# A change to a kernel

A Trainium2 kernel in raw Bass. Each change is traced through the code before it is run; then its result is given, and at the end why.

## The inputs

From the reference program:

~~~python
kernel_name = 'mk_early_fusion_d2_tok_img1024_r4_3ce176'
~~~

The reference program's inputs, by name, type and shape:

~~~text
x: float32 [8, 64, 256, 4]
txt: float32 [8, 32, 256]
L0_tok_Wq_w: float32 [64, 64]
L0_tok_Wq_b: float32 [64]
L0_tok_Wk_w: float32 [64, 64]
L0_tok_Wk_b: float32 [64]
L0_tok_Wv_w: float32 [64, 64]
L0_tok_Wv_b: float32 [64]
L0_tok_w_bias: float32 [256, 256]
L0_tok_out_w: float32 [256, 256]
L0_tok_out_b: float32 [256]
L0_tok_ln_g: float32 [256]
L0_tok_ln_b: float32 [256]
L0_tok_local_mask: bool [256, 256]
L0_attn_W_Q: float32 [512, 256]
L0_attn_W_K: float32 [512, 256]
L0_attn_W_V: float32 [512, 256]
L0_attn_W_g_w: float32 [512, 256]
L0_attn_W_g_b: float32 [512]
L0_attn_W_O: float32 [256, 512]
L0_attn_decay_log: float32 [8]
L0_ffn_weight: float32 [256, 256]
L1_attn_w_qkv: float32 [768, 256]
L1_attn_w_conv1: float32 [256]
L1_ffn_gate_w: float32 [8, 256]
L1_ffn_W1: float32 [8, 384, 256]
L1_ffn_W2: float32 [8, 256, 192]
L1_ffn_Ws1: float32 [768, 256]
L1_ffn_Ws2: float32 [256, 384]
~~~

## The kernel

This version passes the check below. Parts that the changes do not touch are left out, as marked.

~~~python
# ... lines 1 to 3 stand in the diff
F32 = mybir.dt.float32
F32R = mybir.dt.float32r
BF16 = mybir.dt.bfloat16
U8 = mybir.dt.uint8
U32 = mybir.dt.uint32
ALU = mybir.AluOpType
ACT = mybir.ActivationFunctionType
AX = mybir.AxisListType
P = 128
B, F, L, H0 = 8, 64, 256, 4
TXT = 32
D = 256
T = L + TXT
NT = 3
TP = NT * P
ROWS = (P, P, TXT)
NQ = P // TXT
NI = B * T // P
NGR = NI // NT
HA, DK = 8, 64
QR = P // (HA // 2)
DA = HA * DK
E, HE, HS = 8, 192, 384
NJ = E + HS // HE
# ... lines 28 to 31 left out
FC = D // P
WIDTHS = (T, T - P, 2 * TXT)
SCORE_COLS = sum(WIDTHS)
# ... lines 35 to 38 left out
class Steps:
    def __init__(self, eng, sem, start):
        self.eng, self.sem, self.n = eng, sem, start
    def __call__(self, ins):
        self.n = self.n + 1
        ins.then_inc(self.sem, 1)
# ... lines 45 to 58 left out
def token_mixer(nc, g, ins):
    with ExitStack() as ctx:
        def sb(name, shape, dt=F32):
            return ctx.enter_context(nc.sbuf_tensor(name, shape, dt))
        def sem(name):
            return ctx.enter_context(nc.semaphore(name))
        ps = g["ps"]
        hres = g["hres"]
        ident, gam = g["ident"], g["gam"]
# ... lines 68 to 110 left out
        y_done = sem("a_y_done")
# ... lines 112 to 324 left out
        def _(pool):
# ... lines 326 to 356 left out
            for h in range(HA):
                pool.wait_ge(decay_set, h + 1)
                nc.gpsimd.affine_select(out=g["decay"][:, h, 0:T], in_=g["decay"][:, h, 0:T],
                                        compare_op=ALU.is_ge, fill=0.0, base=0, pattern=[[1, T]],
                                        channel_multiplier=-1).then_inc(pool_done, 1)
                pool.wait_ge(pool_done, 2 + 3 * h + 1)
                nc.gpsimd.tensor_copy(g["decay"][:, h, T:T + P + TXT],
                                      g["decay"][:, h, 0:P + TXT]).then_inc(pool_done, 1)
                nc.gpsimd.tensor_copy(g["decay"][:, h, SCORE_COLS - TXT:SCORE_COLS],
                                      g["decay"][:, h, 0:TXT]).then_inc(pool_done, 1)
# ... lines 367 to 378 left out
def setup(nc, g):
    with ExitStack() as ctx:
        zeroed = ctx.enter_context(nc.semaphore("zeroed"))
        block = ctx.enter_context(nc.Block())
        @block.gpsimd
        def _(pool):
            nc.gpsimd.memset(g["mhalf"][:], -0.5)
            nc.gpsimd.memset(g["ident"][:], 0.0).then_inc(zeroed, 1)
            pool.wait_ge(zeroed, 1)
            nc.gpsimd.affine_select(out=g["ident"][:], in_=g["ident"][:], compare_op=ALU.not_equal,
                                    fill=1.0, base=0, pattern=[[-1, P]],
                                    channel_multiplier=1).then_inc(g["ident_ready"], 1)
def norm_stats(nc, step, tiles, stats, mv, ve, tick, var_done, nmu=None):
    for t, tile in enumerate(tiles):
        last = nc.vector.bn_stats(stats[:, t, :], tile)
# ... lines 394 to 396 left out
        last = nc.vector.bn_aggr(mv[:, t, :], stats[:, t, :])
# ... lines 398 to 401 left out
def text_rows(b):
    return slice(TXT * (b % NQ), TXT * (b % NQ) + TXT)
# ... lines 404 to 409 left out
def attention_and_ffn(nc, g, ins):
    with ExitStack() as ctx:
        def sb(name, shape, dt=F32):
            return ctx.enter_context(nc.sbuf_tensor(name, shape, dt))
        def sem(name):
            return ctx.enter_context(nc.semaphore(name))
        ps, hres, ident = g["ps"], g["hres"], g["ident"]
        wa_hi, wa_lo = g["wa_hi"], g["wa_lo"]
        x3, mine, agr, ags = g["x3"], g["mine"], g["agr"], g["ags"]
        NP = HA // 2
        NG = 3 * NP // 2
        AW = SCORE_COLS
# ... lines 422 to 428 left out
        warm = sb("b_warm", [P, 1])
        xn = sb("b_xn", [P, 2, D])
# ... lines 431 to 443 stand in the diff
        y_lo = sb("b_y_lo", [P, NP, L], F32R)
        y_hi_text = sb("b_y_hi_text", [P, NP, P], F32R)
# ... lines 446 to 468 left out
        xsc = sb("c_xsc", [P, NT])
        xinv = sb("c_xinv", [P, NT])
# ... lines 471 to 483 stand in the diff
        tern = qi[:, 0:FC, :]
        wabs = sb("b_wabs", [P, FC])
# ... lines 486 to 492 left out
        tables_done = sem("b_tables_done")
# ... lines 494 to 512 left out
        spread_done = sem("b_spread_done")
# ... lines 514 to 517 left out
        y_done = sem("b_y_done")
# ... lines 519 to 571 left out
        def bank(j):
            return 4 * (j % 2)
        def unit(u):
            return [2 * u, 2 * u + 1] + ([text_tile(u)] if ends(u) else [])
# ... lines 576 to 579 left out
        def of_unit(t, n):
            return t[:, 0:n * D].rearrange("p (c r) -> p c r", c=FC)
# ... lines 582 to 587 stand in the diff
        def _(sp):
            for j in range(NP):
                sp.dma_start(bg[:, j:j + 1], g["W_g_b"].rearrange("(j p a) -> j p a", p=P, a=1)[j]
                             ).then_inc(bias_in, 16)
            for n, t in (("ffn_w", wf), ("hadamard", hraw), ("Wq1", wq1)):
                sp.dma_start(t, ins[n].rearrange("(c p) n -> p c n", p=P)).then_inc(w_in, 16)
            for c in range(FC):
                sp.dma_start(w1c[:, c:c + 1], ins["w_conv1"].rearrange("(c p a) -> c p a", p=P, a=1)[c]
                             ).then_inc(w_in, 16)
# ... lines 597 to 602 stand in the diff
            nc.tensor.transpose(ps[:, 7, 0:P], pick[:], ident[:]).then_inc(tables_done, 1)
            def turn_x(b):
# ... lines 605 to 607 left out
                q = text_rows(b)
                for fc in range(FC):
                    for t in range(2):
                        nc.tensor.transpose(ps[:, fc, t * P:(t + 1) * P], xn[:, t, fc * P:(fc + 1) * P], ident[:])
                    if starts(b):
                        nc.tensor.transpose(ps[:, fc, T:T + P], xn_text[:, fc * P:(fc + 1) * P], ident[:])
                    mm = nc.tensor.transpose(ps[:, fc, L:T], xn_text[q, fc * P:(fc + 1) * P], ident[q, q])
                mm.then_inc(x_turned, 1)
            def pair(b, i):
                for k in range(2):
                    block = (NP + 2 * i if i < 2 else 2 * i - NP if i < NP else 2 * i + NP) + k
                    cols = slice(block * P, (block + 1) * P)
# ... lines 620 to 623 left out
            def value_rows(b, tiles):
                cols = slice(2 * DA, 3 * DA)
                for t in tiles:
                    rows = slice(t * P, t * P + P) if t < 2 else slice(T, T + P)
# ... lines 628 to 664 left out
            def spread_out(b):
                pe.wait_ge(gate_read, 2 * (b + 1))
                for half in range(2):
                    pe.wait_ge(rd_done, 2 * b + half + 1)
                    cols = slice(half * T // 2, (half + 1) * T // 2)
                    for j in (0, 2, 3):
# ... lines 671 to 673 left out
                        if half and j:
                            mm.then_inc(spread_done, 1)
# ... lines 676 to 772 left out
            def ternary(u):
                pe.wait_ge(qt_done, u + 1)
                n = len(unit(u))
# ... lines 776 to 781 left out
            def agent_sums(u):
                pe.wait_ge(ag_done, u + 1)
# ... lines 784 to 790 stand in the diff
                    scores(b, 1)
                    values(b, 0)
# ... lines 793 to 829 left out
        def _(act):
            act.wait_ge(tables_done, 1)
            nc.scalar.copy(spread[:], ps[:, 7, 0:P]).then_inc(tables_done, 1)
            act.wait_ge(bias_in, 16 * NP)
            def norm(b):
                act.wait_ge(rstd_done, 2 * b + 2)
                ge(act, x_turned, b)
                for t in range(NT if starts(b) else 2):
                    last = nc.scalar.activation(xn[:, t, :] if t < 2 else xn_text[:],
                                                hres[:, 2 * b + t if t < 2 else text_tile(b), :], ACT.Identity,
                                                bias=shift[:, t, :], scale=rstd[:, t, :])
# ... lines 841 to 951 left out
        def _(dve):
# ... lines 953 to 974 left out
            def take(b, j):
# ... lines 976 to 978 left out
                nc.vector.tensor_tensor(yt[:, j, :], ps[:, 6 + j % 2, 0:T], sg[:, j, :], ALU.mult
                                        ).then_inc(y_done, 1)
            def split_y(b):
# ... lines 982 to 984 left out
                nc.vector.tensor_tensor(y_lo[:], yt[:, :, 0:L], y_hi[:].bitcast(F32), ALU.subtract).then_inc(y_lo_done, 1)
# ... lines 986 to 1005 left out
            def split_x(b):
                dve.wait_ge(hi_done, b + 1)
                nc.vector.tensor_tensor(x_lo[:, b % 2, :, 0:width(b)], ps[:, 0:2, 0:width(b)],
                                        x_hi[:, b % 2, :, 0:width(b)].bitcast(F32), ALU.subtract).then_inc(lo_done, 1)
            def invert(b):
# ... lines 1011 to 1014 left out
                for half in range(2):
                    cols = slice(half * T // 2, (half + 1) * T // 2)
                    nc.vector.reciprocal(rd[:, cols], rd[:, cols]).then_inc(rd_done, 1)
            def divide(b):
                dve.wait_ge(gate_read, 2 * (b + 1))
                dve.wait_ge(spread_done, 3 * b + 2)
                nc.vector.tensor_tensor(sg[:, 3, :], ps[:, 7, 0:T], sg[:, 3, :], ALU.mult).then_inc(sg_done, 1)
                dve.wait_ge(spread_done, 3 * b + 3)
# ... lines 1023 to 1026 left out
            def residual(b):
                dve.wait_ge(wo_done, wo_count(b) + 2)
                for t in range(2):
                    r = hres[:, 2 * b + t, :]
                    ins = nc.vector.tensor_tensor(r, ps[:, 6, t * D:t * D + D], r, ALU.add)
                ins.then_inc(res_done, 1)
# ... lines 1033 to 1035 left out
                nc.vector.tensor_tensor(r, ps[:, 2, 0:D], r, ALU.add).then_inc(res_done, 1)
            def ffn_weights():
                dve.wait_ge(w_in, 16 * (3 + FC))
                dve.wait_ge(pool_prep, 1)
                nc.vector.memset(roundc[:], ROUND)
                step = Steps(dve, prep, 0)
                nc.vector.tensor_copy(identb[:], ident[:])
                step(nc.vector.tensor_reduce(wabs[:], wf, AX.X, ALU.add, apply_absolute_value=True))
                step(nc.vector.tensor_scalar(wsc[:], wabs[:], 1.0 / D, 1e-5, ALU.mult, ALU.max))
                for s, f in enumerate((0.5, -0.5)):
                    last = nc.vector.tensor_scalar(wlim[:, :, s], wsc[:], f, None, ALU.mult)
                step(last)
# ... lines 1048 to 1050 left out
                for c in range(FC):
                    last = nc.vector.scalar_tensor_tensor(out=tern[:, c, :], in0=wf[:, c, :], scalar=wlim[:, c, 0:1],
                                                          in1=tneg[:, c, :], op0=ALU.is_gt, op1=ALU.subtract)
# ... lines 1054 to 1073 left out
            def split_unit(u):
                dve.wait_ge(f_hi_done, u + 1)
                n = len(unit(u))
                nc.vector.tensor_tensor(of_unit(f_lo, n), turned_rows(n), of_unit(f_hi, n).bitcast(F32),
                                        ALU.subtract).then_inc(f_lo_done, 1)
            def scale(u):
# ... lines 1080 to 1084 left out
                nc.vector.reciprocal(xinv[:, 0:n], xsc[:, 0:n]).then_inc(inv_done, 1)
            def quantise(u):
# ... lines 1087 to 1090 left out
                nc.vector.tensor_scalar(qi[:, 0:n], qm[:, 0:n], ROUND, None, ALU.subtract).then_inc(q_done, 1)
# ... lines 1092 to 1099 left out
            def agent_norm_sums(u):
# ... lines 1101 to 1103 left out
                norm_stats(nc, step, [hres[:, i, :] for i in unit(u)], stats3, mv3, ve3, tick, var3_done,
                           nmu3[:, 0:len(unit(u))])
            def agents(u):
                dve.wait_ge(x3_done, u + 1)
                for t, i in enumerate(unit(u)):
                    last = nc.vector.tensor_tensor_reduce(junk[:, t, :], x3[:, i, :], ub[:], 1.0, 0.0,
                                                          ALU.mult, ALU.add, agr[:, i:i + 1])
                last.then_inc(agr_done, 1)
                dve.wait_ge(agr_done, u + 1)
                if u == 0:
# ... lines 1114 to 1120 stand in the diff
                u, n = b - 1, b + 1
                if is_batch(b):
# ... lines 1123 to 1173 left out
        def _(pool):
# ... lines 1175 to 1192 left out
            def agent_root(u):
                n = len(unit(u))
                pool.wait_ge(var3_done, u + 1)
                ge(pool, x3_done, u)
                powers(rstd3, ve3, n).then_inc(rstd3_done, 1)
                pool.wait_ge(rstd3_done, 2 * u + 1)
# ... lines 1199 to 1204 stand in the diff
                for b in range(B):
                    nc.gpsimd.memset(mine[:, 2 * b:2 * b + 2, b:b + 1], 1.0)
                nc.gpsimd.affine_select(out=text, in_=text, compare_op=ALU.is_ge, fill=0.0, base=0,
                                        pattern=[[P, NI - 2 * B], [-TXT, B]], channel_multiplier=1).then_inc(mine_set, 1)
                pool.wait_ge(mine_set, 2)
                nc.gpsimd.affine_select(out=text, in_=text, compare_op=ALU.is_ge, fill=0.0, base=TXT - 1,
                                        pattern=[[-P, NI - 2 * B], [TXT, B]], channel_multiplier=-1).then_inc(mine_set, 1)
            nc.gpsimd.memset(ones, 1.0).then_inc(pool_prep, 1)
            for b in steps:
# ... lines 1214 to 1220 left out
                if is_batch(n):
                    pool.wait_ge(phi_done, NP * n + 3)
                    for j in range(NP // 2):
                        pool.wait_ge(z_done, NP * n + j + 1)
                        nc.gpsimd.tensor_tensor(z[:, j, :], z[:, j, :], qk[:, j, 0:T], ALU.mult).then_inc(qz_done, 1)
                if b == -1:
                    pool.wait_ge(tables_done, 2)
                    nc.gpsimd.tensor_copy(wo_hi[:], g["wo"][:]).then_inc(tables_done, 1)
                    pool.wait_ge(tables_done, 3)
                    nc.gpsimd.tensor_tensor(wo_lo[:], g["wo"][:], wo_hi[:].bitcast(F32), ALU.subtract
                                            ).then_inc(tables_done, 1)
                    masks()
def agent_attention(nc, g, ins):
    with ExitStack() as ctx:
        def sb(name, shape, dt=F32):
            return ctx.enter_context(nc.sbuf_tensor(name, shape, dt))
# ... lines 1237 to 1263 stand in the diff
        sel_ready = sem("e_sel_ready")
        pe_done = sem("e_pe_done")
        act_done = sem("e_act_done")
        dve_done = sem("e_dve_done")
        scored = sem("e_scored")
        spread_done = sem("e_spread_done")
        sums_read = sem("e_sums_read")
# ... lines 1271 to 1289 stand in the diff
                             ins["W2_t"][e].rearrange("(c p) n -> p c n", p=HE // 2)).then_inc(later_in, 16)
            sp.dma_start(g["ws2"][:], ins["Ws2_t"].rearrange("(c p) n -> p c n", p=P)).then_inc(later_in, 16)
# ... lines 1292 to 1409 stand in the diff
                                               ALU.mult, ALU.add, score[:, i:i + 1]).then_inc(scored, 1)
            dve.wait_ge(scored, NI)
# ... lines 1412 to 1445 stand in the diff
    with ExitStack() as ctx:
        def sb(name, shape, dt=F32):
            return ctx.enter_context(nc.sbuf_tensor(name, shape, dt))
        g["w1_hi"] = sb("w1_hi", [P, FC, NJ * 2 * HE], F32R)
        g["w1_lo"] = sb("w1_lo", [P, FC, NJ * 2 * HE], F32R)
# ... lines 1451 to 1461 stand in the diff
    n = score.shape[1]
    mx, ex, p, c, one, two, rank = bufs
    def over(t):
        return t[:].to_broadcast([P, n, E])
    step(nc.vector.tensor_reduce(mx[:, :, 0], score, AX.X, ALU.max))
    step(nc.vector.tensor_tensor(ex[:], score, over(mx), ALU.subtract))
    yield
    step(nc.vector.tensor_reduce(mx[:, :, 0], p[:], AX.X, ALU.add))
    step(nc.vector.reciprocal(mx[:, :, 0], mx[:, :, 0]))
    step(nc.vector.tensor_tensor(p[:], p[:], over(mx), ALU.mult))
# ... lines 1472 to 1480 left out
def mixture(nc, g, out):
    with ExitStack() as ctx:
        def sb(name, shape, dt=F32):
            return ctx.enter_context(nc.sbuf_tensor(name, shape, dt))
        def sem(name):
            return ctx.enter_context(nc.semaphore(name))
        ps, hres, ident = g["ps"], g["hres"], g["ident"]
        w1_hi, w1_lo, w2, ws2 = g["w1_hi"], g["w1_lo"], g["w2"], g["ws2"]
        x_rows = nc.dram_tensor("x_rows", (P * NI, D), F32, kind="Internal").ap()
        y_rows = nc.dram_tensor("y_rows", (1 + 2 * P * NI + P * NB, D), F32, kind="Internal").ap()
        NC = HS // P
        FIRST = 4
        UNITS = NC * NGR
# ... lines 1494 to 1541 stand in the diff
        spare = sb("r_spare", [P, NB])
        dst = sb("r_dst", [P, NB])
# ... lines 1544 to 1547 left out
        tiles = g["kv"][:].rearrange("p a c d -> p (a c) d")
        xg = [tiles[:, u, :] for u in range(NX)]
# ... lines 1550 to 1558 stand in the diff
        rstd_done = sem("d_rstd_done")
        xn_done = sem("d_xn_done")
# ... lines 1561 to 1587 left out
        y_done = sem("f_y_done")
# ... lines 1589 to 1596 left out
        def _(sp):
# ... lines 1598 to 1601 left out
            def fetch(i):
                rows = y_rows[1:1 + 2 * NI * P].rearrange("(k i p) f -> p i k f", k=2, p=P)
                sp.dma_start(yg[:, i % NG], rows[:, i]).then_inc(fetched[i % NG], 16)
# ... lines 1605 to 1608 left out
            for i in range(NI):
# ... lines 1610 to 1615 left out
                else:
                    for b in range((i - 2 * B) * NQ, (i - 2 * B + 1) * NQ):
                        sp.dma_start(out[b, L:T], hres[text_rows(b), i, :]).then_inc(out_stored, 16)
# ... lines 1619 to 2010 left out
        def _(pool):
# ... lines 2012 to 2015 left out
            def constants():
# ... lines 2017 to 2027 left out
                nc.gpsimd.memset(upper[:], 1.0).then_inc(const, 1)
                pool.wait_ge(const, 1)
                nc.gpsimd.affine_select(out=upper[:], in_=upper[:], compare_op=ALU.is_gt, fill=0.0, base=0,
                                        pattern=[[1, P]], channel_multiplier=-1).then_inc(const, 1)
# ... lines 2032 to 2034 left out
                nc.gpsimd.affine_select(out=join[:], in_=join[:], compare_op=ALU.not_equal, fill=float(P), base=0,
                                        pattern=[[-1, NB]], channel_multiplier=1).then_inc(const, 1)
                pool.wait_ge(const, 4)
                nc.gpsimd.affine_select(out=join[:], in_=join[:], compare_op=ALU.not_equal, fill=1.0, base=-NB,
                                        pattern=[[-1, NB]], channel_multiplier=1).then_inc(const, 1)
            def tile_part():
                pool.wait_ge(hot_done, 1)
                nc.gpsimd.tensor_tensor(val[:, :, 0, :], same[:], tile_no[:].rearrange(
                    "p k (i a) -> p (k i) a", a=1).to_broadcast([P, 2 * NI, NB]), ALU.mult).then_inc(const, 1)
# ... lines 2044 to 2061 left out
            for u in range(2):
                pool.wait_ge(x_stored[u], 16 * NGR // 2)
# ... lines 2064 to 2068 left out
def build(nc, ins, out):
    with ExitStack() as ctx:
        def sb(name, shape, dt=F32):
            return ctx.enter_context(nc.sbuf_tensor(name, shape, dt))
        g = {
            "ps": ctx.enter_context(nc.psum_tensor("ps", [P, 8, 512], F32)),
            "hres": sb("hres", [P, NI, D]),
            "ident": sb("ident", [P, P]),
            "mhalf": sb("mhalf", [P, 8]),
# ... lines 2078 to 2084 stand in the diff
            "identb": sb("identb", [P, P], BF16),
            "roundc": sb("roundc", [P, 1]),
            "ident_ready": ctx.enter_context(nc.semaphore("ident_ready")),
        }
        setup(nc, g)
        with ExitStack() as attn:
            def sba(name, shape, dt=F32):
                return attn.enter_context(nc.sbuf_tensor(name, shape, dt))
            g["wa_hi"] = sba("wa_hi", [P, FC, 4 * DA], F32R)
            g["wa_lo"] = sba("wa_lo", [P, FC, 4 * DA], F32R)
            g["gam"] = sba("gam", [P, HA])
# ... lines 2096 to 2101 left out
def kernel(**inputs):
# ... lines 2103 to 2132 left out
    ins = {n[3:]: nc.dram_tensor(n, a.shape, mybir.dt.from_np(a.dtype), kind="ExternalInput").ap()
# ... lines 2134 to 2142 left out
~~~

## The check

Each version is built for the chip and then run in the instruction-level simulator with its race detector on. The run must end, and the outputs must be finite and agree with the reference within bounds. A version can fail by a data race, a semaphore race, a deadlock, NaN or inf, wrong values, a read of memory that it has not written, or a refusal by the build. The simulator fills memory that was never written with NaN and refuses most reads of bytes that still belong to an earlier tile.

## Change 1, to the kernel above

~~~diff
--- before.py
+++ after.py
@@ -1,3 +1,4 @@
+import itertools
 from contextlib import ExitStack
 import concourse.bass as bass
 from concourse import mybir
@@ -431,13 +432,14 @@
         xn_text = sb("b_xn_text", [P, D])
         x_hi = sb("b_x_hi", [P, 2, FC, T + P], F32R)
         x_lo = sb("b_x_lo", [P, 2, FC, T + P], F32R)
-        qk = sb("b_qk", [P, 2 * NP, T])
         ex = sb("b_ex", [P, 2, 2, T])
         v = sb("b_v", [P, 2, DA])
         v_text = sb("b_v_text", [P, DA])
-        sg = sb("b_sg", [P, NP, T])
-        z = sb("b_z", [P, NP, T])
-        a = sb("b_a", [P, 2, 2, AW])
+        held = g["w1raw"][:].rearrange("p c n -> p (c n)")
+        qk = held[:, 0:2 * NP * T].rearrange("p (j t) -> p j t", j=2 * NP)
+        sg = held[:, 2 * NP * T:3 * NP * T].rearrange("p (j t) -> p j t", j=NP)
+        z = held[:, 3 * NP * T:4 * NP * T].rearrange("p (j t) -> p j t", j=NP)
+        a = held[:, 4 * NP * T:4 * NP * T + 4 * AW].rearrange("p (u r w) -> p u r w", u=2, r=2)
         rd = sb("b_rd", [P, T])
         yt = sb("b_yt", [P, NP, T])
         y_hi = sb("b_y_hi", [P, NP, L], F32R)
@@ -471,13 +473,14 @@
         qm = sb("c_qm", [P, NT, D])
         qi = sb("c_qi", [P, NT, D], BF16)
         q_t = sb("c_q_t", [P, NT * D], F32R)
-        junk = sb("c_junk", [P, NT, D])
+        junk = g["wo"][:, 0:NT, :]
         wf = f_xn[:, 0:FC, :]
         ones = f_xn[:, 2, 0:P]
         hraw = qm[:, 0:FC, :]
         wrow = qm[:, 2, :]
-        wq1 = junk[:, 0:FC, :]
-        w1b = junk[:, 2, :].rearrange("p (c r) -> p c r", c=FC)
+        spare = held[:, 4 * NP * T:4 * NP * T + 3 * D]
+        wq1 = spare[:, 0:FC * D].rearrange("p (c d) -> p c d", c=FC)
+        w1b = spare[:, FC * D:].rearrange("p (c r) -> p c r", c=FC)
         tern_t = wf
         tneg = yt[:].rearrange("p j t -> p (j t)")[:, 0:FC * D].rearrange("p (c d) -> p c d", c=FC)
         diag = yt[:].rearrange("p j t -> p (j t)")[:, FC * D:FC * D + FC * P].rearrange("p (c r) -> p c r", c=FC)
@@ -582,6 +585,7 @@
         q_turn = ps[:, 2, :].bitcast(BF16)
         def is_batch(b):
             return 0 <= b < B
+        order = [i for u in range(B) for i in unit(u)]
         steps = range(-2, B + 3)
         block = ctx.enter_context(nc.Block())
         @block.sync
@@ -597,6 +601,12 @@
             for i, n in enumerate(("Wk1_t", "Wv1", "Wv1_t")):
                 sp.dma_start(g["kv"][:, i], ins[n].rearrange("(c p) n -> p c n", p=P)).then_inc(kv_in, 16)
             sp.wait_ge(kv_in, 16 * 3)
+            sp.wait_ge(y_done, NP * B)
+            for e in range(E):
+                sp.dma_start(g["w1raw"][:, :, e * 2 * HE:(e + 1) * 2 * HE],
+                             ins["W1_t"][e].rearrange("(c p) n -> p c n", p=P)).then_inc(g["w1_in"], 16)
+            sp.dma_start(g["w1raw"][:, :, E * 2 * HE:],
+                         ins["Ws1_t"].rearrange("(c p) n -> p c n", p=P)).then_inc(g["w1_in"], 16)
         @block.tensor
         def _(pe):
             pe.wait_ge(pick_set, 4)
@@ -784,7 +794,9 @@
                 if u == 0:
                     pe.wait_ge(y_done, NP * B)
                 for i in unit(u):
-                    nc.tensor.matmul(ps[0:B, 7, 0:D], ags[:, i, :], x3[:, i, :], start=i == 0, stop=i == NI - 1)
+                    n = order.index(i)
+                    nc.tensor.matmul(ps[text_rows(n), 7, 0:D], ags[:, i, :], x3[:, i, :], start=n < NQ,
+                                     stop=n >= NI - NQ)
             for b in steps:
                 u = b - 1
                 if is_batch(b):
@@ -1114,7 +1126,7 @@
                     dve.wait_ge(mine_set, 3)
                 for i in unit(u)[::2]:
                     n = 2 if i < 2 * B else 1
-                    last = nc.vector.tensor_tensor(ags[:, i:i + n, :], mine[:, i:i + n, :], agr[:, i:i + n].rearrange(
+                    last = nc.vector.tensor_tensor(ags[:, i:i + n, 0:B], mine[:, i:i + n, :], agr[:, i:i + n].rearrange(
                         "p (i a) -> p i a", a=1).to_broadcast([P, n, B]), ALU.mult)
                 last.then_inc(ag_done, 1)
             for b in steps:
@@ -1199,6 +1211,9 @@
                 nc.gpsimd.tensor_tensor(shift3[:, 0:n], nmu3[:, 0:n], rstd3[:, 0:n], ALU.mult).then_inc(rstd3_done, 1)
             def masks():
                 text = mine[:, 2 * B:NI, :]
+                nc.gpsimd.memset(ags[:], 0.0)
+                for q in range(NQ):
+                    nc.gpsimd.tensor_copy(g["fold"][text_rows(q), :], ident[text_rows(q), text_rows(q)])
                 nc.gpsimd.memset(mine[:, 0:2 * B, :], 0.0)
                 nc.gpsimd.memset(text, 1.0).then_inc(mine_set, 1)
                 pool.wait_ge(mine_set, 1)
@@ -1237,27 +1252,26 @@
         def sem(name):
             return ctx.enter_context(nc.semaphore(name))
         ps, hres, ident, x3 = g["ps"], g["hres"], g["ident"], g["x3"]
-        mine, agr = g["mine"], g["agr"]
-        sel = sb("e_sel", [B, B, P])
-        sel_text = sb("e_sel_text", [B, NI - 2 * B, P])
-        fold = sb("e_fold", [P, TXT])
-        arow = sb("e_arow", [B, D])
-        acol = sb("e_acol", [P, FC, B])
-        mx = sb("e_mx", [B, 2])
-        ex = sb("e_ex", [B, D])
-        su = sb("e_su", [B, 2])
-        rs = sb("e_rs", [B, 2])
-        attn_t = sb("e_attn_t", [P, FC, B])
-        w8 = sb("e_w8", [B, D])
+        mine, agr, fold = g["mine"], g["agr"], g["fold"]
+        pt = g["ags"]
+        wide = sb("e_wide", [P, 3, FC, P])
+        acol, attn_t, px = (wide[:, i] for i in range(3))
+        sel = sb("e_sel", [P, B, P])
+        sel_text = sb("e_sel_text", [P, NI - 2 * B, P])
+        arow = sb("e_arow", [P, D])
+        mx = sb("e_mx", [P, 2])
+        ex = sb("e_ex", [P, D])
+        su = sb("e_su", [P, 2])
+        rs = sb("e_rs", [P, 2])
+        diag = sb("e_diag", [B, B])
+        w8 = sb("e_w8", [P, D])
         junk = sb("e_junk", [P, 4, D])
         score = sb("e_score", [P, NI])
         score_text = sb("e_score_text", [P, NI - 2 * B, B])
         pr = sb("e_pr", [B, T])
         pr_text = sb("e_pr_text", [B, NQ, TXT])
-        pt = sb("e_pt", [P, NI, B])
-        pxs = sb("e_pxs", [B, D])
-        px = sb("e_px", [P, FC, B])
-        av = sb("e_av", [B, D])
+        pxs = sb("e_pxs", [P, D])
+        av = sb("e_av", [P, D])
         zero = sb("e_zero", [P, NI])
         tok = sb("e_tok", [P, NI])
         rtok = sb("e_rtok", [P, NI])
@@ -1271,19 +1285,19 @@
         sums_turned = sem("e_sums_turned")
         text_done = sem("e_text_done")
         w_rounded = sem("e_w_rounded")
-        w1_in = sem("e_w1_in")
         later_in = sem("e_later_in")
         def part_of(w, b):
             n = NJ * 2 * HE // NGR
             return w[:, :, b * n:(b + 1) * n]
+        def strip(n):
+            return slice(TXT * (n % NQ), TXT * (n % NQ) + TXT)
+        def in_strips(t):
+            return t.rearrange("p c (q r) -> p c q r", q=NQ)[:, :, :, 0:B]
+        def columns(bank):
+            return ps[:, bank, 0:FC * B].rearrange("p (c a b) -> p c a b", c=FC, a=1).to_broadcast([P, FC, NQ, B])
         block = ctx.enter_context(nc.Block())
         @block.sync
         def _(sp):
-            for e in range(E):
-                sp.dma_start(g["w1raw"][:, :, e * 2 * HE:(e + 1) * 2 * HE],
-                             ins["W1_t"][e].rearrange("(c p) n -> p c n", p=P)).then_inc(w1_in, 16)
-            sp.dma_start(g["w1raw"][:, :, E * 2 * HE:],
-                         ins["Ws1_t"].rearrange("(c p) n -> p c n", p=P)).then_inc(w1_in, 16)
             sp.dma_start(g["gate"][:], ins["gate_t"].rearrange("(c p) n -> p c n", p=P)).then_inc(later_in, 16)
             for e in range(E):
                 sp.dma_start(g["w2"][:, :, e, :],
@@ -1292,118 +1306,120 @@
             sp.wait_ge(later_in, 16 * (2 + E))
         @block.gpsimd
         def _(pool):
-            nc.gpsimd.memset(sel[:], 0.0).then_inc(sel_ready, 1)
-            nc.gpsimd.memset(sel_text[:], 0.0).then_inc(sel_ready, 1)
-            pool.wait_ge(sel_ready, 2)
-            nc.gpsimd.affine_select(out=sel[:], in_=sel[:], compare_op=ALU.not_equal, fill=1.0, base=0,
-                                    pattern=[[-1, B], [0, P]], channel_multiplier=1).then_inc(sel_ready, 1)
-            blocks = sel_text[:].rearrange("b t (q r) -> b (t q) r", q=NQ)
-            nc.gpsimd.affine_select(out=blocks, in_=blocks, compare_op=ALU.not_equal, fill=1.0, base=0,
-                                    pattern=[[-1, B], [0, TXT]], channel_multiplier=1).then_inc(sel_ready, 1)
+            nc.gpsimd.memset(wide[:], 0.0).then_inc(sel_ready, 1)
+            nc.gpsimd.tensor_copy(sel[:], fold[:, 0:B].rearrange("p (b a) -> p b a", a=1).to_broadcast([P, B, P])
+                                  ).then_inc(sel_ready, 1)
+            nc.gpsimd.tensor_copy(sel_text[:].rearrange("p t (q r) -> p (t q) r", q=NQ),
+                                  fold[:, 0:B].rearrange("p (b a) -> p b a", a=1).to_broadcast([P, B, TXT])
+                                  ).then_inc(sel_ready, 1)
             for b in range(NGR):
                 pool.wait_ge(w_rounded, b + 1)
                 nc.gpsimd.tensor_tensor(part_of(g["w1_lo"], b), part_of(g["w1raw"], b),
                                         part_of(g["w1_hi"], b).bitcast(F32), ALU.subtract)
         def spread_of(i):
-            bank, half = (i // 4, (i // 2) % 2) if i < 2 * B else (6, i - 2 * B)
+            bank, half = (i // 2, 0) if i < 2 * B else (i - 2 * B + B // 2, 1)
             return ps[:, bank, half * D:half * D + D]
         def spread(row):
             for b in range(B):
-                mm = nc.tensor.matmul(spread_of(2 * b), sel[:, b, :], row[:], start=True, stop=True)
-                if b % 2:
+                mm = nc.tensor.matmul(spread_of(2 * b), sel[strip(b), b, :], row[strip(b), :], start=True, stop=True)
+                if b == B // 2 - 1:
                     mm.then_inc(spread_done, 1)
             for t in range(NI - 2 * B):
-                mm = nc.tensor.matmul(spread_of(2 * B + t), sel_text[:, t, :], row[:], start=True, stop=True)
+                mm = nc.tensor.matmul(spread_of(2 * B + t), sel_text[strip(t), t, :], row[strip(t), :],
+                                      start=True, stop=True)
             mm.then_inc(spread_done, 1)
         @block.tensor
         def _(pe):
             pe.wait_ge(sums_read, 1)
             for c in range(FC):
-                mm = nc.tensor.transpose(ps[:, 5, c * B:(c + 1) * B], arow[:, c * P:(c + 1) * P], ident[0:B, 0:B])
+                mm = nc.tensor.matmul(ps[:, 5, c * B:(c + 1) * B], arow[:, c * P:(c + 1) * P], fold[:, 0:B],
+                                      start=True, stop=True)
             mm.then_inc(sums_turned, 1)
             pe.wait_ge(sums_read, 2)
             for c in range(FC):
-                mm = nc.tensor.matmul(ps[0:B, 4, 0:D], acol[:, c, :], g["kv"][:, 0, c, :],
+                mm = nc.tensor.matmul(ps[:, 4, 0:D], acol[:, c, :], g["kv"][:, 0, c, :],
                                       start=c == 0, stop=c == FC - 1)
             mm.then_inc(pe_done, 1)
             pe.wait_ge(act_done, 1)
             for c in range(FC):
-                mm = nc.tensor.transpose(ps[:, 5, c * B:(c + 1) * B], ex[:, c * P:(c + 1) * P], ident[0:B, 0:B])
+                mm = nc.tensor.transpose(ps[:, 5, c * B:(c + 1) * B], ex[0:B, c * P:(c + 1) * P], ident[0:B, 0:B])
             mm.then_inc(pe_done, 1)
             pe.wait_ge(dve_done, 3)
             for c in range(FC):
-                mm = nc.tensor.matmul(ps[0:B, 6, 0:D], attn_t[:, c, :], g["kv"][:, 1, c, :],
+                mm = nc.tensor.matmul(ps[:, 6, 0:D], attn_t[:, c, :], g["kv"][:, 1, c, :],
                                       start=c == 0, stop=c == FC - 1)
             mm.then_inc(pe_done, 1)
-            pe.wait_ge(dve_done, 4)
-            pe.wait_ge(sel_ready, 4)
+            pe.wait_ge(dve_done, 5)
+            pe.wait_ge(sel_ready, 3)
             spread(w8)
             pe.wait_ge(scored, NI)
             for t in range(2):
                 nc.tensor.transpose(ps[0:B, 7, t * P:t * P + P], score[:, t:2 * B:2], ident[:])
-            pe.wait_ge(text_done, 2)
+            pe.wait_ge(text_done, 1)
             for t in range(NI - 2 * B):
                 mm = nc.tensor.matmul(ps[0:B, 7, L:T], score_text[:, t, :], fold[:],
                                       start=t == 0, stop=t == NI - 2 * B - 1)
             mm.then_inc(pe_done, 1)
-            pe.wait_ge(act_done, 2)
+            pe.wait_ge(dve_done, 8)
             for t in range(2):
-                nc.tensor.transpose(ps[:, 4, t * B:(t + 1) * B], pr[:, t * P:t * P + P], ident[0:B, 0:B])
-            pe.wait_ge(text_done, 3)
-            nc.tensor.matmul(ps[:, 4, 2 * B:3 * B], pr_text[:].rearrange("b q r -> b (q r)"), ident[0:B, 0:B],
+                nc.tensor.matmul(ps[:, 4, t * B:(t + 1) * B], pr[:, t * P:t * P + P], diag[:], start=True, stop=True)
+            pe.wait_ge(act_done, 4)
+            nc.tensor.matmul(ps[:, 4, 2 * B:3 * B], pr_text[:].rearrange("b q r -> b (q r)"), diag[:],
                              start=True, stop=True).then_inc(pe_done, 1)
-            pe.wait_ge(dve_done, 7)
+            pe.wait_ge(dve_done, 9)
             for i in range(NI):
-                mm = nc.tensor.matmul(ps[0:B, 5, 0:D], pt[:, i, :], x3[:, i, :], start=i == 0, stop=i == NI - 1)
+                mm = nc.tensor.matmul(ps[strip(i), 5, 0:D], pt[:, i, :], x3[:, i, :], start=i < NQ, stop=i >= NI - NQ)
             mm.then_inc(pe_done, 1)
-            pe.wait_ge(dve_done, 8)
+            pe.wait_ge(dve_done, 12)
             for c in range(FC):
-                mm = nc.tensor.transpose(ps[:, 6, c * B:(c + 1) * B], pxs[:, c * P:(c + 1) * P], ident[0:B, 0:B])
+                mm = nc.tensor.matmul(ps[:, 6, c * B:(c + 1) * B], pxs[:, c * P:(c + 1) * P], fold[:, 0:B],
+                                      start=True, stop=True)
             mm.then_inc(pe_done, 1)
-            pe.wait_ge(dve_done, 9)
+            pe.wait_ge(dve_done, 13)
             for c in range(FC):
-                mm = nc.tensor.matmul(ps[0:B, 7, 0:D], px[:, c, :], g["kv"][:, 2, c, :],
+                mm = nc.tensor.matmul(ps[:, 7, 0:D], px[:, c, :], g["kv"][:, 2, c, :],
                                       start=c == 0, stop=c == FC - 1)
             mm.then_inc(pe_done, 1)
-            pe.wait_ge(dve_done, 10)
+            pe.wait_ge(dve_done, 14)
             spread(av)
         @block.scalar
         def _(act):
-            for q in range(NQ):
-                rows = slice(q * TXT, q * TXT + TXT)
-                last = nc.scalar.copy(fold[rows, :], ident[rows, rows])
-            last.then_inc(text_done, 1)
             def round_w1(b):
                 nc.scalar.copy(part_of(g["w1_hi"], b), part_of(g["w1raw"], b)).then_inc(w_rounded, 1)
+            act.wait_ge(g["w1_in"], 16 * (E + 1))
+            round_w1(0)
+            round_w1(1)
             act.wait_ge(dve_done, 1)
-            nc.scalar.activation(ex[:], ps[0:B, 4, 0:D], ACT.Exp, bias=mx[:, 0:1],
+            nc.scalar.activation(ex[:], ps[:, 4, 0:D], ACT.Exp, bias=mx[:, 0:1],
                                  accum_out=su[:, 0:1]).then_inc(act_done, 1)
-            act.wait_ge(w1_in, 16 * (E + 1))
-            for b in range(NGR // 2):
+            for b in range(2, NGR):
                 round_w1(b)
-            act.wait_ge(dve_done, 5)
-            nc.scalar.activation(pr[:], ps[0:B, 7, 0:T], ACT.Exp, bias=mx[:, 1:2],
-                                 accum_out=su[:, 1:2]).then_inc(act_done, 1)
-            for b in range(NGR // 2, NGR):
-                round_w1(b)
-            act.wait_ge(scored, NI + 1)
+            act.wait_ge(dve_done, 4)
             nc.scalar.activation(tok[:], zero[:], ACT.Exp).then_inc(act_done, 1)
+            act.wait_ge(dve_done, 6)
+            nc.scalar.activation(pr[:], ps[0:B, 7, 0:T], ACT.Exp, bias=mx[0:B, 1:2],
+                                 accum_out=su[0:B, 1:2]).then_inc(act_done, 1)
+            act.wait_ge(act_done, 3)
+            nc.scalar.copy(pr_text[:], pr[:, L:T].rearrange("b (a r) -> b a r", a=1).to_broadcast([B, NQ, TXT])
+                           ).then_inc(act_done, 1)
         @block.vector
         def _(dve):
-            nc.vector.tensor_scalar(arow[:], ps[0:B, 7, 0:D], float(D) ** -0.5, None, ALU.mult).then_inc(sums_read, 1)
+            nc.vector.tensor_scalar(arow[:], ps[:, 7, 0:D], float(D) ** -0.5, None, ALU.mult).then_inc(sums_read, 1)
             dve.wait_ge(sums_turned, 1)
-            nc.vector.tensor_copy(acol[:].rearrange("p c b -> p (c b)"), ps[:, 5, 0:FC * B]).then_inc(sums_read, 1)
+            dve.wait_ge(sel_ready, 1)
+            nc.vector.tensor_copy(in_strips(acol), columns(5)).then_inc(sums_read, 1)
             dve.wait_ge(pe_done, 1)
-            nc.vector.tensor_reduce(mx[:, 0:1], ps[0:B, 4, 0:D], AX.X, ALU.max, negate=True).then_inc(dve_done, 1)
+            nc.vector.tensor_reduce(mx[:, 0:1], ps[:, 4, 0:D], AX.X, ALU.max, negate=True).then_inc(dve_done, 1)
             dve.wait_ge(act_done, 1)
             nc.vector.reciprocal(rs[:, 0:1], su[:, 0:1]).then_inc(dve_done, 1)
             dve.wait_ge(pe_done, 2)
-            nc.vector.tensor_copy(attn_t[:].rearrange("p c b -> p (c b)"), ps[:, 5, 0:FC * B]).then_inc(dve_done, 1)
+            nc.vector.tensor_copy(in_strips(attn_t), columns(5)).then_inc(dve_done, 1)
+            nc.vector.tensor_tensor(zero[:], agr[:], agr[:], ALU.subtract).then_inc(dve_done, 1)
             dve.wait_ge(pe_done, 3)
             dve.wait_ge(dve_done, 2)
-            nc.vector.tensor_scalar(w8[:], ps[0:B, 6, 0:D], rs[:, 0:1], None, ALU.mult).then_inc(dve_done, 1)
+            nc.vector.tensor_scalar(w8[:], ps[:, 6, 0:D], rs[:, 0:1], None, ALU.mult).then_inc(dve_done, 1)
             for i in range(NI):
-                dve.wait_ge(spread_done, i // 4 + 1)
+                dve.wait_ge(spread_done, 1 if i < B else 2)
                 if i >= 4:
                     dve.wait_ge(scored, i - 3)
                 nc.vector.tensor_tensor_reduce(junk[:, i % 4, :], x3[:, i, :], spread_of(i), 1.0, 0.0,
@@ -1412,34 +1428,32 @@
             text = slice(2 * B, NI)
             nc.vector.tensor_tensor(score_text[:], mine[:, text, :], score[:, text].rearrange(
                 "p (t a) -> p t a", a=1).to_broadcast([P, NI - 2 * B, B]), ALU.mult).then_inc(text_done, 1)
-            nc.vector.tensor_tensor(zero[:], agr[:], agr[:], ALU.subtract).then_inc(scored, 1)
             dve.wait_ge(pe_done, 4)
-            nc.vector.tensor_reduce(mx[:, 1:2], ps[0:B, 7, 0:T], AX.X, ALU.max, negate=True).then_inc(dve_done, 1)
-            dve.wait_ge(act_done, 2)
-            nc.vector.tensor_copy(pr_text[:], pr[:, L:T].rearrange("b (a r) -> b a r", a=1).to_broadcast([B, NQ, TXT])
-                                  ).then_inc(text_done, 1)
-            nc.vector.reciprocal(rs[:, 1:2], su[:, 1:2]).then_inc(dve_done, 1)
+            nc.vector.tensor_reduce(mx[0:B, 1:2], ps[0:B, 7, 0:T], AX.X, ALU.max, negate=True).then_inc(dve_done, 1)
+            dve.wait_ge(act_done, 3)
+            nc.vector.reciprocal(rs[0:B, 1:2], su[0:B, 1:2]).then_inc(dve_done, 1)
+            dve.wait_ge(dve_done, 7)
+            nc.vector.tensor_scalar(diag[:], ident[0:B, 0:B], rs[0:B, 1:2], None, ALU.mult).then_inc(dve_done, 1)
             dve.wait_ge(pe_done, 5)
-            nc.vector.tensor_tensor(pt[:, 0:2 * B, :].rearrange("p (b t) k -> p b t k", t=2),
+            nc.vector.tensor_tensor(pt[:, 0:2 * B, 0:B].rearrange("p (b t) k -> p b t k", t=2),
                                     mine[:, 0:2 * B, :].rearrange("p (b t) k -> p b t k", t=2),
                                     ps[:, 4, 0:2 * B].rearrange("p (a t k) -> p a t k", a=1, t=2).to_broadcast(
                                         [P, B, 2, B]), ALU.mult)
-            nc.vector.tensor_tensor(pt[:, text, :], mine[:, text, :], ps[:, 4, 2 * B:3 * B].rearrange(
+            nc.vector.tensor_tensor(pt[:, text, 0:B], mine[:, text, :], ps[:, 4, 2 * B:3 * B].rearrange(
                 "p (a k) -> p a k", a=1).to_broadcast([P, NI - 2 * B, B]), ALU.mult).then_inc(dve_done, 1)
+            dve.wait_ge(act_done, 2)
+            nc.vector.reciprocal(rtok[:], tok[:]).then_inc(dve_done, 1)
+            dve.wait_ge(dve_done, 10)
+            nc.vector.tensor_tensor(tok[:], tok[:], rtok[:], ALU.mult).then_inc(dve_done, 1)
             dve.wait_ge(pe_done, 6)
-            nc.vector.tensor_copy(pxs[:], ps[0:B, 5, 0:D]).then_inc(dve_done, 1)
+            nc.vector.tensor_copy(pxs[:], ps[:, 5, 0:D]).then_inc(dve_done, 1)
             dve.wait_ge(pe_done, 7)
-            nc.vector.tensor_copy(px[:].rearrange("p c b -> p (c b)"), ps[:, 6, 0:FC * B]).then_inc(dve_done, 1)
+            nc.vector.tensor_copy(in_strips(px), columns(6)).then_inc(dve_done, 1)
             dve.wait_ge(pe_done, 8)
-            dve.wait_ge(dve_done, 6)
-            nc.vector.tensor_scalar(av[:], ps[0:B, 7, 0:D], rs[:, 1:2], None, ALU.mult).then_inc(dve_done, 1)
-            dve.wait_ge(act_done, 3)
-            nc.vector.reciprocal(rtok[:], tok[:]).then_inc(dve_done, 1)
+            nc.vector.tensor_copy(av[:], ps[:, 7, 0:D]).then_inc(dve_done, 1)
             dve.wait_ge(dve_done, 11)
-            nc.vector.tensor_tensor(tok[:], tok[:], rtok[:], ALU.mult).then_inc(dve_done, 1)
-            dve.wait_ge(dve_done, 12)
             for i in range(NI):
-                dve.wait_ge(spread_done, B // 2 + 1 + i // 4 + 1)
+                dve.wait_ge(spread_done, 3 if i < B else 4)
                 nc.vector.scalar_tensor_tensor(out=hres[:, i, :], in0=spread_of(i), scalar=tok[:, i:i + 1],
                                                in1=hres[:, i, :], op0=ALU.mult, op1=ALU.add)
 def phase_cd(nc, g, ins, out):
@@ -1451,11 +1465,7 @@
         g["gate"] = sb("gate", [P, FC, E])
         g["w2"] = sb("w2", [HE // 2, 2, E, D])
         g["ws2"] = sb("ws2", [P, HS // P, D])
-        with ExitStack() as agent:
-            def sba(name, shape, dt=F32):
-                return agent.enter_context(nc.sbuf_tensor(name, shape, dt))
-            g["w1raw"] = sba("w1raw", [P, FC, NJ * 2 * HE])
-            agent_attention(nc, g, ins)
+        agent_attention(nc, g, ins)
         mixture(nc, g, out)
 NB = 2 * B * T // P + E * (P - 1) // P
 def top_two(nc, step, score, bufs):
@@ -1494,48 +1504,53 @@
         NX, NY, NG = 4, 4, 5
         LAG = 8
         PART = 2 * NI // 6
+        held = g["w1raw"][:].rearrange("p c n -> p (c n)")
+        firsts = list(itertools.accumulate((0, 2 * NT * D, 2 * TP, NI * 2 * NB, NI * NB, 2 * HE, 4 * P, 4 * P, P, P, P, P,
+                                             *7 * (NI * E,))))
+        def place(n, rows=P):
+            return held[0:rows, firsts[n]:firsts[n + 1]]
         stats = sb("d_stats", [P, NT, 6])
         mv = sb("d_mv", [P, 2, NT, 2])
         ve = sb("d_ve", [P, 2, NT, 1])
         rstd = sb("d_rstd", [P, 2, NT, 1])
         tick = sb("d_tick", [P, 1])
-        xn = sb("d_xn", [P, 2, NT, D])
+        xn = place(0).rearrange("p (u t f) -> p u t f", u=2, t=NT)
         x_hi = sb("d_x_hi", [P, NGR, FC, TP], F32R)
         x_lo = sb("d_x_lo", [P, NGR, FC, TP], F32R)
         g_hi = sb("d_g_hi", [P, FC, E], F32R)
         g_lo = sb("d_g_lo", [P, FC, E], F32R)
-        s_si = sb("d_si", [P, 2, TP])
+        s_si = place(1).rearrange("p (u r) -> p u r", u=2)
         old = g["x3"][:].rearrange("p i f -> p (i f)")
         s_ht = old[:, 0:2 * NC * TP].rearrange("p (b i r) -> p b i r", b=2, i=NC)
         sct = sb("d_sct", [E, TP])
         score = sb("d_score", [P, NI, E])
         mx = sb("r_mx", [P, NI, 1])
-        ex = sb("r_ex", [P, NI, E])
-        pr = sb("r_pr", [P, NI, E])
-        cc = sb("r_cc", [P, NI, E])
+        ex = place(15).rearrange("p (i e) -> p i e", e=E)
+        pr = place(16).rearrange("p (i e) -> p i e", e=E)
+        cc = place(17).rearrange("p (i e) -> p i e", e=E)
         pick = [sb("r_one", [P, NI, E]), sb("r_two", [P, NI, E])]
         rank = sb("r_rank", [P, NI, E])
         both = sb("r_both", [P, NI, E])
-        upper = sb("r_upper", [P, P])
-        ones = sb("r_ones", [P, P])
-        cnt = sb("r_cnt", [P, E, NI])
-        cum = sb("r_cum", [P, E, NI])
-        keep = sb("r_keep", [P, E, NI])
+        upper = place(7)
+        ones = place(8)
+        cnt = place(11).rearrange("p (e i) -> p e i", e=E)
+        cum = place(12).rearrange("p (e i) -> p e i", e=E)
+        keep = place(13).rearrange("p (e i) -> p e i", e=E)
         nblk = sb("r_nblk", [P, E])
         bend = sb("r_bend", [P, E])
         base = sb("r_base", [P, E])
-        slot = sb("r_slot", [P, NI, E])
+        slot = place(14).rearrange("p (i e) -> p i e", e=E)
         sk = sb("r_sk", [P, 2, NI])
         blk = sb("r_blk", [P, 2, NI])
         row = sb("r_row", [P, 2, NI])
         wk = sb("r_wk", [P, 2, NI])
         tile_no = sb("r_tile_no", [P, 2, NI])
         row_no = sb("r_row_no", [P, 1])
-        cols = sb("r_cols", [P, P])
+        cols = place(9)
         hot = old[:, 2 * NC * TP:].bitcast(BF16).rearrange("p (n r) -> p n r", n=2 * NI)
-        same = sb("r_same", [P, 2 * NI, NB], BF16)
-        val = sb("r_val", [P, 2 * NI, 2, NB], BF16)
-        parts = sb("r_parts", [2 * NB, P])
+        val = place(2).bitcast(BF16).rearrange("p (n w j) -> p n w j", n=2 * NI, w=2)
+        same = place(3).bitcast(BF16).rearrange("p (n j) -> p n j", n=2 * NI)
+        parts = place(10, 2 * NB)
         join = sb("r_join", [2 * NB, NB])
         src = sb("r_src", [P, NB])
         late = sb("r_late", [P, NB])
@@ -1550,9 +1565,9 @@
         yo = [tiles[:, NX, :], tiles[:, NX + 1, :], sb("f_yo2", [P, D])[:], g["ub"][:]]
         split = g["ffw"][:].rearrange("p a c d -> p (a c) d")
         e_hi, e_lo = split[:, 0:3], split[:, 3:6]
-        e_si = sb("f_si", [P, 2, HE])
-        hg = sb("f_hg", [P, 2, 2 * P])
-        e_ht = sb("f_ht", [HE // 2, 2, 2, P])
+        e_si = place(4).rearrange("p (u h) -> p u h", u=2)
+        hg = place(5).rearrange("p (u h) -> p u h", u=2)
+        e_ht = place(6, HE // 2).rearrange("p (u k m) -> p u k m", u=2, k=2)
         yg = x_hi[:, 0:FIRST].bitcast(F32).rearrange("p b c r -> p (b c r)")[:, 0:NG * 2 * D].rearrange("p (u k f) -> p u k f", u=NG, k=2)
         ln_steps = sem("d_ln_steps")
         var_done = sem("d_var_done")
@@ -2078,7 +2093,10 @@
             "x3": sb("x3", [P, NI, D]),
             "mine": sb("mine", [P, NI, B]),
             "agr": sb("agr", [P, NI]),
-            "ags": sb("ags", [P, NI, B]),
+            "ags": sb("ags", [P, NI, TXT]),
+            "fold": sb("fold", [P, TXT]),
+            "w1raw": sb("w1raw", [P, FC, NJ * 2 * HE]),
+            "w1_in": ctx.enter_context(nc.semaphore("w1_in")),
             "kv": sb("kv", [P, 3, FC, D]),
             "ffw": sb("f_w", [P, 3, FC, D], F32R),
             "ub": sb("f_ub", [P, D]),
~~~

### Trace

1. The diff, hunk by hunk.
- Imports `itertools`.
- `qk`, `sg`, `z`, `a` become views of `held`, which is `g["w1raw"]`.
- `junk` becomes `g["wo"][:, 0:NT, :]`; `wq1` and `w1b` move onto `spare`, which overlaps `a`.
- Adds `order`, the tile order of the units.
- The W1 loads move to the sync queue of `attention_and_ffn`, behind `y_done`, counted on `g["w1_in"]`.
- `agent_sums` accumulates in four partition strips of bank 7.
- `ags` is written in columns `0:B`.
- `masks()` gains a memset of `ags` and four copies into `g["fold"]`.
- `agent_attention` buffers grow to 128 partitions; new `wide`, `diag`; `pt` is `ags`.
- `strip`, `in_strips`, `columns` are added; the W1 loads leave.
- The engine blocks are rewritten: `spread_of`, `spread`, banks 0 to 7, many of the waits.
- The tail of the vector block is renumbered.
- `phase_cd` loses the local `w1raw`.
- Two hunks place `mixture` buffers in `held`.
- `build` gains `fold`, `w1raw`, `w1_in`; `ags` widens to 32 columns.

2. Sizes. T = 288, NP = 4, NI = 18, NQ = 4, NJ = 10, so `held` has 2 × 3840 = 7680 floats. AW = 288 + 160 + 64 = 512. `a` runs from 4608 to 6656, `spare` from 4608 to 5376; both fit. In `mixture`, NB = 36 + 7 = 43. The pieces are 1536, 768, 1548, 774, 384, 512, 512, 4 × 128 and 7 × 144, which sum to 7554, under 7680. `val` needs 36 × 2 × 43 = 3096 bf16 values, 1548 words, and `same` needs 774. The shapes agree. The SBUF totals cannot be formed from the printed lines.

3. `spare` over `a`. The DMA writes `wq1` at the start, and `ffn_weights` waits `w_in` at 16 × 5. The first write of `a`, the last reads of `wq1` and `w1b`, and their waits are left out.

4. The W1 load over `qk`, `sg`, `z`, `a`. It is issued after `sp.wait_ge(y_done, NP * B)`, value 32. `take` increments `y_done` once per `yt` product, and the last one reads `sg[:, j, :]`, so the printed reads of `sg` are complete. The waits that put the readers of `a`, `qk` and `z` ahead of `take` are left out. The reader side is closed by `act.wait_ge(g["w1_in"], 16 * (E + 1))`, 144 for nine DMAs; the pool reads `w1raw` only after `w_rounded`.

5. `junk` on `g["wo"]`. The pool's last printed read of `wo` is the `wo_lo` subtraction at b = -1, which raises `tables_done` to 4. `masks()` follows it on the same queue and raises `mine_set` later. In `agents(0)` the write of `junk[:, t, :]` stands behind `dve.wait_ge(x3_done, 1)` and ahead of the `mine_set` wait, so `mine_set` does not order it. Whether the chain to `x3_done` passes a wait on `tables_done` is left out.

6. `masks()`. The memset of `ags` carries no increment. The vector engine writes `ags[:, i:i + n, 0:B]` after `dve.wait_ge(mine_set, 3)`, raised by later pool instructions. The Trainium skill, GPSIMD Engine Reference, describes each Q7 core as working its own partitions of successive instructions in turn, and warns about reads across cores; the memset is per partition, so the later completions cover it. `ident` comes from the `setup` block, and `fold` is first read in the next block.

7. `agent_sums`. `order` holds 18 tiles. n = 0 to 3 start strips 0 to 3, n = 14 to 17 stop strips 2, 3, 0, 1. `ags[:, i, :]` is 128 × 32, so each output fills one quadrant. Do four open groups in bank 7 clear each other? The Trainium skill, PSUM — Partial Sum Buffer, states that a starting matmul clears bits only in the quadrants it writes, so the groups are independent. All 128 partitions of `ps[:, 7, 0:D]` are written, rows 8 to 31 of each strip as zero, and the matmul with `fold[:, 0:B]` sums the strips. The `pt` loop repeats the pattern in bank 5.

8. Semaphore counts. `dve_done`: mx 1, rs 2, attn_t 3, zero 4, w8 5, mx 6, rs 7, diag 8, pt 9, rtok 10, tok 11, pxs 12, px 13, av 14. The PE waits 3, 5, 8, 9, 12, 13, 14 match their operands. `act_done`: ex 1, tok 2, pr 3, pr_text 4; the waits match. `text_done` now has one increment and a wait for 1. `sel_ready`: three increments in pool order, with `wide` first. No cycle appears. `wide` is zeroed before `in_strips(acol)`, so padded rows give exp(0), finite sums, and finite `w8`.

9. `spread_of`. Tiles 0 to 15 go to bank i // 2, columns 0:256. Tile 16 goes to bank 4 and tile 17 to bank 5, columns 256:512. `spread` issues: b = 0 bank 0 strip 0; b = 1 bank 1 strip 1; b = 2, 3 banks 2, 3, then `spread_done` 1; b = 4 bank 4 strip 0; b = 5 bank 5 strip 1; b = 6, 7 banks 6, 7; t = 0 bank 4 strip 0; t = 1 bank 5 strip 1, then `spread_done` 2. The operands have 32 partitions, so these are row tiles. The same PSUM page forbids different row tiles in one bank together; banks 4 and 5 each see one row tile twice, which is allowed. The vector loop reads banks 0 to 3 for i < 8 after value 1, and banks 4 to 7 after value 2. Values 3 and 4 serve the second call alike.

10. Can the increment on the t = 1 matmul vouch for banks 6 and 7, written from other row tiles? The Trainium skill, TensorE: Matmul & The Clock Gate, states that matmuls end in program order, so one increment on the last is sound. That closes it for values 1 and 2.

11. Neighbours of `spread`. The first call overwrites banks 4, 5, 6, 7. Bank 4 readers: `mx` (dve 1) and the Exp (`act_done` 1, waited by the PE). Bank 5: `acol` (`sums_read` 2) and `attn_t` (3). Bank 6: `w8` (5). Bank 7: `arow` (`sums_read` 1). Afterwards the transposes into bank 7 wait `scored` 18. The second call waits `dve_done` 14, after `av` has read bank 7; the scalar read of bank 7 finished at `act_done` 3. The earlier full-array matmul into bank 7 is behind `pe_done` 8 through `av`.

12. Remaining values. Normalising through `diag` replaces the late scale of `av`. `pt` columns 8:32 keep their zeros; the PE's last reads of `ags` lie in the earlier block. `in_strips` and `columns` both give 128 × 2 × 4 × 8. The first accesses of the placed `mixture` buffers fall in a later block than the pool's last `w1raw` read; most of their lines are left out.

13. Weighing. No printed line shows a certain fault. The open places are the aliases of steps 3, 4 and 5, where a data race would arise if the omitted waits fall short. The riskiest new access is the W1 load over the attention buffers, closed for the printed readers by `sp.wait_ge(y_done, NP * B)`. The forecast is a pass, with a data race as the likeliest failure.

Verdict before the run: it passes the check (chance of passing: 60 in 100).

### Result

The version failed with a data race.

~~~text
RaceCondition: Serialization hazard (Pool instruction with Q7 core 2 reading SBUF partitions 32-47 then Pool instruction with Q7 core 0 reading SBUF partitions 32-47): the earlier instruction is Pool instruction #87 and engine Pool is only synchronized with Pool instructions through #86 when the current instruction issues; two Q7 cores both reading, or both writing, the same 16 SBUF partitions at the same time can corrupt data and hang the Pool engine (seen on trn2 hardware). Make the Pool engine wait for the earlier instruction's completion before it issues the current one.
Earlier instruction:
I-4132 :  PL TensorTensor wait:S[b_tables_done]>=3 out=[dt.float32r@b_wo_lo_set:[[1024, 128], [1, 1024]]] in=[dt.float32@wo_set:[[1024, 128], [1, 1024]], dt.float32@b_wo_hi_set:[[1024, 128], [1, 1024]]] op=AluOpType.subtract  update:S[b_tables_done]++1
Current instruction:
I-4135 :  PL TensorCopy out=[dt.float32@fold_set+1024:[[32, 32], [1, 32]]] in=[dt.float32@ident_set+4128:[[128, 32], [1, 32]]] 
~~~

## Trying a fix

The message pairs two Pool instructions in `attention_and_ffn`. Instruction #87 is the `wo_lo` subtraction over 128 partitions, where core 2 reads partitions 32-47. I-4135 is the new copy into `g["fold"]` for q = 1: its source starts at partition 32, so core 0 reads 32-47. Pool waits for `tables_done` 3, but not for the subtraction's own increment to 4, before `masks()` adds the copies. Step 6 judged only the memset of `ags` and missed this. The slip recurs on the write side: the `ags` memset before the copies and the `mine` memset after them span all partitions with a different core mapping. A repair can separate the copies from both neighbours or take them off Pool. One wait on `tables_done` would leave the other pairs open, so the vector engine, which already copies `ident` in `ffn_weights`, is the simpler home.

~~~diff
--- before.py
+++ after.py
@@ -1053,4 +1053,6 @@
                 step = Steps(dve, prep, 0)
                 nc.vector.tensor_copy(identb[:], ident[:])
+                for q in range(NQ):
+                    nc.vector.tensor_copy(g["fold"][text_rows(q), :], ident[text_rows(q), text_rows(q)])
                 step(nc.vector.tensor_reduce(wabs[:], wf, AX.X, ALU.add, apply_absolute_value=True))
                 step(nc.vector.tensor_scalar(wsc[:], wabs[:], 1.0 / D, 1e-5, ALU.mult, ALU.max))
@@ -1213,6 +1215,4 @@
                 text = mine[:, 2 * B:NI, :]
                 nc.gpsimd.memset(ags[:], 0.0)
-                for q in range(NQ):
-                    nc.gpsimd.tensor_copy(g["fold"][text_rows(q), :], ident[text_rows(q), text_rows(q)])
                 nc.gpsimd.memset(mine[:, 0:2 * B, :], 0.0)
                 nc.gpsimd.memset(text, 1.0).then_inc(mine_set, 1)
~~~

All printed Pool instructions in `masks()` now start at partition 0, so the core mapping stays fixed around them. The vector copies read `ident` beside the existing `identb` copy, and `fold` is first read in the next block, so no count changes and no buffer grows. The remaining risk is a fault the early stop hid: `w1raw` loading over `qk`, `z` and `a`, `junk` over `wo`, or the placed `mixture` buffers, whose waits are partly left out. A pass is somewhat more likely than not. Chance of passing: 66 in 100.

The patched version passed the check.

The run confirms that moving the copies to the vector engine removes the reported hazard and uncovers no second fault. It cures the fault; the patched version was not run on a chip. No run tested the two memset pairs alone. The pool queue gives up filling `fold`; the rest of the change stays. "Step 6 judged only the memset" is false: it also weighed the source and first read of `fold`. No other printed place needs mending.

## Why change 1 failed

The deciding rule comes from the message: two Q7 cores must not both read, or both write, the same 16 partitions at once. It holds even where the tensors differ, and the cores are counted from the operand's start partition.

The unwaited call to `masks()` also stands in the passing kernel. There its instructions all span 128 partitions from partition 0, so each partition keeps one core, and `fold` was filled by `nc.scalar.copy`. By the message, which cites trn2 hardware, a chip could corrupt data or hang.

The trace in hindsight. Step 6 went wrong. It traced the memset of `ags`, then dismissed the four copies with "`ident` comes from the `setup` block, and `fold` is first read in the next block." That checks who writes and reads the tensors, not the neighbours on the pool queue. It took each core to keep "its own partitions of successive instructions" whatever the start partition of the operand.

The printed code showed the change: `text_rows(q)` starts at partitions 0, 32, 64 and 96 on `nc.gpsimd`, where the removed copies ran on the scalar engine. Step 5 had noted that the subtraction raises `tables_done` to 4 and that `masks()` follows, without noting that no pool wait for 4 stands between them.

The counts of steps 2, 7, 8 and 9 hold on recount. Step 13's "No printed line shows a certain fault" is false, and it named the wrong riskiest access. The aliases left open in steps 3 to 5 remain in the patched version, and the simulator raised nothing there.

To carry over. When a change adds or moves onto GpSimd an instruction, compare the start partitions of its operands with those of the pool instructions before and after it.
